# A change to a kernel

A Trainium2 kernel in raw Bass. Each change is traced through the code before it is run; then its result is given, and at the end why.

## The inputs

From the reference program:

~~~python
kernel_name = 'mk_conv_preact_d4_conv_nchw8_r4_adc212'
~~~

The reference program's inputs, by name, type and shape:

~~~text
x: float32 [2, 8, 256, 256]
L0_conv_w1: float32 [8, 256, 1024]
L0_conv_b1: float32 [8, 1024]
L0_conv_w2: float32 [8, 1024, 256]
L0_conv_b2: float32 [8, 256]
L1_conv_weight: float32 [8, 8, 3, 3]
L1_conv_bias: float32 [8]
L2_conv_w1: float32 [8, 256, 1024]
L2_conv_b1: float32 [8, 1024]
L2_conv_w2: float32 [8, 1024, 256]
L2_conv_b2: float32 [8, 256]
L3_conv_w1: float32 [8, 256, 1024]
L3_conv_b1: float32 [8, 1024]
L3_conv_w2: float32 [8, 1024, 256]
L3_conv_b2: float32 [8, 256]
~~~

## The kernel

This version passes the check below. Parts that the changes do not touch are left out, as marked.

~~~python
from contextlib import ExitStack
import concourse.bass as bass
import concourse.mybir as mybir
F32 = mybir.dt.float32
F32R = mybir.dt.float32r
ALU = mybir.AluOpType
ACT = mybir.ActivationFunctionType
AX = mybir.AxisListType
B, C, N, D, H = 2, 8, 256, 256, 1024
PART = 128
DC = D // PART
NC = N // PART
TOK = B * N
HT = H // PART
NPAIR = C // 2
LAYERS = 3
EXPERTS = LAYERS * C
BCOLS = C * HT + C * DC
GN_EPS = 1e-5
RING = 4
GROUPS = 2
SPAN = PART // GROUPS
SQUARE = 32
# ... lines 24 to 34 left out
BOTH = tuple(range(B))
HALVED = (C - 1, C)
PASSES = [(E, bs) for E in range(EXPERTS) for bs in (((0,), (1,)) if E in HALVED else (BOTH,))]
UNITS = HT * len(PASSES)
FINAL = len(PASSES) - 1
def pass_of(E, b):
    return next(p for p, (e, bs) in enumerate(PASSES) if e == E and b in bs)
def first_pass(E):
    return pass_of(E, 0)
def last_pass(E):
    return pass_of(E, B - 1)
def unit(p, t):
    return HT * p + t
# ... lines 48 to 51 left out
SPLITS = [(p, b) for p, (E, bs) in enumerate(PASSES) for b in bs]
def split_no(p, b):
    return SPLITS.index((p, b))
def evicted_by(p):
    return DC * (p + 1)
PA, PB, PC, PD = (pass_of(E, b) for E in HALVED for b in range(B))
def split_steps():
    at = {}
    for p, b in SPLITS[2:]:
        if p == PD:
            at[unit(PC, 6)] = (p, b)
        elif p != PC:
            at[unit(p - 1, (5 if p == 2 else 2) + 2 * b)] = (p, b)
    return at
# ... lines 66 to 68 left out
def split_by(E, k):
    return 8 * E + [chunk(E, i) for i in range(8)].index(k) + 1
def weight_steps():
    at = {0: [(0, 2)], 1: [(0, 3), (0, 4)], 2: [(0, 5), (0, 6)], 3: [(0, 7)]}
    for E in range(1, EXPERTS):
        p = first_pass(E) - 1
        steps = [unit(p, t) for t in range(HT)]
        if E == 1:
            steps = [3, 4, 4, 5, 5, 6, 7, 7]
        elif E == C:
            steps = [unit(q, t) for q in (PA, PB) for t in (1, 3, 5, 7)]
        elif E == C + 1:
            steps = [unit(PC, 7)] + [unit(PD, t) for t in range(1, 8)]
        for k, u in enumerate(steps):
            at.setdefault(u, []).append((E, k))
    return at
SPLIT_AT = split_steps()
WEIGHTS_AT = weight_steps()
TURNS = (11, 13, 14, 15, 25, 27, 29, 31)
# ... lines 88 to 135 stand in the diff
    parts = []
    while d < end:
        n = min(end, (d // SPAN + 1) * SPAN) - d
        parts.append((j, n, d // PART, d % PART // SPAN, d % SPAN))
        d, j = d + n, j + n
    return parts
PIECES_BACK = sum(len(rows_back(k)) for k in range(NBLK))
def blocks(q):
    b, i = divmod(q, TILES)
    return b, slice(2 * i, min(2 * i + 2, NBLK))
def tile_width(q):
    b, own = blocks(q)
    return own.stop - own.start
def build(nc, x, w1, b1, w2, b2, cw, cb, out):
    x1_dram = nc.dram_tensor("x1_scratch", (C, DP, TOK), F32, kind="Internal").ap()
    with ExitStack() as ctx:
        def sb(name, shape, dt=F32, where=ctx):
            return where.enter_context(nc.sbuf_tensor(name, shape, dt))
        def bank(name):
            return ctx.enter_context(nc.psum_tensor(name, [PART, 512], F32))
        def sem(name):
            return ctx.enter_context(nc.semaphore(name))
# ... lines 158 to 162 left out
        XT = sb("XT", [PART, DC, C, B, N])
        W1raw = sb("W1raw", [PART, DC, H])
        W2raw = sb("W2raw", [PART, HT, D])
        W1h = sb("W1h", [PART, 2, DC, H], F32R)
        W1l = sb("W1l", [PART, 2, DC, H], F32R)
        W2h = sb("W2h", [PART, 2, HT, D], F32R)
        W2l = sb("W2l", [PART, 2, HT, D], F32R)
        XN = sb("XN", [PART, DC, B, N])
        Xh = sb("Xh", [PART, 2, DC, B, N], F32R)
# ... lines 172 to 192 stand in the diff
        member = sb("member", [PART, NPAIR, 2, ROWS])
        group = sb("group", [PART, NPAIR])
        of_group = sb("of_group", [PART, NPAIR, 2])
        conv_bias = sb("conv_bias", [PART, C])
        conv_mean = sb("conv_mean", [PART, 1])
        conv_abs = sb("conv_abs", [PART, C * KS * KS])
        conv_sum = sb("conv_sum", [PART, 1])
# ... lines 200 to 207 left out
        with ExitStack() as use:
            NAT = sb("NAT", [PART, NPAIR, B, 2, NC, D], F32, use)
        with ExitStack() as use:
            XFIN = sb("XFIN", [PART, 2, DC, B, N], F32, use)
            OUTT = sb("OUTT", [PART, B, NC * D], F32, use)
        XC = sb("XC", [PART, B, NBLK, NP])
# ... lines 214 to 217 left out
        ACC = [[bank(f"ACC_{i}_{m}") for m in range(DC)] for i in range(2)]
        STAT = bank("STAT")
        TR = bank("TR")
        ROT = [ACC[1][0], ACC[1][1], ACC[0][0], ACC[0][1]]
        x_first = [sem(f"x_first{i}") for i in range(2 * B)]
        x_in = [sem(f"x_in{g}") for g in range(1, NPAIR)]
        w1_first = [sem(f"w1_first{hh}") for hh in range(2)]
        w2_first = [sem(f"w2_first{hh}") for hh in range(2)]
        w1_in, w2_in, bias_in, conv_in = sem("w1_in"), sem("w2_in"), sem("bias_in"), sem("conv_in")
        consts, diag_zero = sem("consts"), sem("diag_zero")
        in_turned = sem("in_turned")
# ... lines 229 to 236 stand in the diff
                                                 sem("g2_done"))
        evicted = sem("evicted")
        prep = sem("prep")
        x1_out, xc_in = sem("x1_out"), sem("xc_in")
        x1_last = [sem(f"x1_last{b}") for b in range(B)]
        xc_last = [sem(f"xc_last{b}") for b in range(B)]
        cst_done, pads = sem("cst_done"), sem("pads")
        cn_done, chi, clo, conv_mm, cadded = (sem("cn_done"), sem("chi"), sem("clo"), sem("conv_mm"), sem("cadded"))
        mean_fixed = sem("mean_fixed")
        x2_in = [sem(f"x2_in{b}") for b in range(B)]
        out_evac = sem("out_evac")
        final_in, final_done, final_dve = sem("final_in"), sem("final_done"), sem("final_dve")
        out_st = [sem(f"out_st{b}") for b in range(B)]
        block = ctx.enter_context(nc.Block())
# ... lines 251 to 256 stand in the diff
            return (ACC[PC % 2] + [TR])[q % BANKS]
        def w1_loaded(E):
            return 16 * min(E, C - 1) + 16 * GROUPS * max(E + 1 - C, 0)
        def w2_columns(w, E):
            return w.rearrange("p t (c g i) -> p (t c) g i", c=DC, g=GROUPS)
        def w2_stored(w, E):
            if E < C or E == EXPERTS - 1:
# ... lines 264 to 271 left out
        def same_slot(p):
            E, bs = PASSES[p]
            return [pass_of(E - 2, b) for b in bs] if E >= 2 else []
        @block.sync
        def _(sp):
# ... lines 277 to 280 left out
            def load_squares(g, e):
                for b in range(B):
                    for k in range(NSQ):
                        own = x[b, 2 * g + e, 0, SQUARE * k:SQUARE * (k + 1)]
                        runs = bass.AP(tensor=own.tensor, offset=own.offset,
# ... lines 286 to 288 left out
            def load_biases():
                for f in range(LAYERS):
# ... lines 291 to 293 left out
            def load_w1(E):
                f, e = divmod(E, C)
                wait(sp, wlo, split_by(E - 1, 3) if E else 0)
# ... lines 297 to 302 left out
            def load_w2(E):
                f, e = divmod(E, C)
                wait(sp, wlo, 8 * E)
# ... lines 306 to 326 left out
            def load_conv():
# ... lines 328 to 332 left out
                sp.dma_start(conv_bias[:], cb.unsqueeze(0).broadcast_to([PART, C])).then_inc(conv_in, 16)
            def store_x1(e, bs, done):
                sp.wait_ge(evicted, evicted_by(pass_of(e, bs[-1])))
                cols = slice(bs[0] * N, (bs[-1] + 1) * N)
                rows = x1_dram[e, :, cols].rearrange("r (b n) -> r b n", n=N)
                for i, b in enumerate(bs):
                    sp.dma_start(rows[1:D + 1, i].rearrange("(c p) n -> p c n", p=PART), XT[:, :, e, b]
                                 ).then_inc(done, 16)
                    sp.dma_start(rows[D + 1:DP, i], XT[PART - 1:PART, DC - 1, e, b].unsqueeze(1)
                                 .broadcast_to([1, DP - D - 1, N])).then_inc(done, 16)
                sp.dma_start(rows[0:1], XT[0:1, 0, e, bs[0]:bs[-1] + 1]).then_inc(done, 16)
# ... lines 344 to 352 left out
            def give_back(q):
                b, own = blocks(q)
                sp.wait_ge(cadded, q + 1)
                for j, n, c, g, i in rows_back(own.start):
                    sp.dma_start(XT[GROUPS * i + g:GROUPS * (i + n):GROUPS, c, :, b],
                                 XC[j * C:(j + n) * C, b, own.start, 1:N + 1]).then_inc(x2_in[b], 16)
            for E in range(3, C + 1):
                store_x1(E - 3, BOTH, x1_out)
                load_w1(E)
                for e in READ_BACK.get(E, ()):
                    load_xc(e, BOTH, x1_out, 80 * (E - 2), xc_in)
# ... lines 364 to 369 left out
            store_x1(C - 2, BOTH, x1_out)
            load_xc(C - 2, BOTH, x1_out, 80 * (C - 1), xc_in)
# ... lines 372 to 384 left out
            def store_out(e, b, n):
# ... lines 386 to 394 left out
                for k in range(NSQ):
                    own = out[b, e, 0, run * k:run * (k + 1)]
                    runs = bass.AP(tensor=own.tensor, offset=own.offset,
# ... lines 398 to 413 left out
        def _(pool):
            nc.gpsimd.memset(ident[:], 0.0).then_inc(diag_zero, 1)
            nc.gpsimd.memset(ones_mean[:], 1.0 / PART).then_inc(consts, 1)
            nc.gpsimd.memset(half[:], -0.5).then_inc(consts, 1)
# ... lines 418 to 421 left out
                                    pattern=[[-1, PART]], channel_multiplier=1).then_inc(consts, 1)
            pool.wait_ge(diag_zero, 3)
            for kw in range(KS):
                nc.gpsimd.affine_select(out=diag[:, kw], in_=diag[:, kw], compare_op=ALU.not_equal, fill=1.0,
                                        base=C * (1 - kw), pattern=[[-1, C], [-C, ROWS]], channel_multiplier=1
                                        ).then_inc(consts, 1)
            nc.gpsimd.affine_select(out=member[:], in_=member[:], compare_op=ALU.not_equal, fill=1.0, base=0,
# ... lines 429 to 438 stand in the diff
                nc.gpsimd.tensor_copy(XC[:, b, :, 0:1], XC[:, b, :, 1:2]).then_inc(pads, 1)
                nc.gpsimd.tensor_copy(XC[:, b, :, NP - 1:NP], XC[:, b, :, N:N + 1]).then_inc(pads, 1)
                pool.wait_ge(pads, 2 + 2 * b)
            def normalise_tile(q):
                b, own = blocks(q)
                if q == 0:
                    pool.wait_ge(prep, 5 + KS + KS * (KS + 2))
                wait(pool, conv_mm, q - CRING + 1)
                nc.gpsimd.tensor_scalar(CN[:, q % CRING, 0:tile_width(q)], XC[:, b, own], CST[:, b:b + 1],
                                        CST[:, B + b:B + b + 1], ALU.mult, ALU.add).then_inc(cn_done, 1)
            for J in range(NJOBS):
                rstd(J)
                if J == 0:
                    pool.wait_ge(bias_in, 16 * 2 * LAYERS)
                    nc.gpsimd.tensor_copy(bias2_apart[:].rearrange("r (i g) -> r g i", g=GROUPS),
                                          bias2_rows[:].rearrange("r (g i) -> r g i", g=GROUPS)).then_inc(bias_moved, 1)
# ... lines 455 to 461 stand in the diff
        def _(act):
            def x_evac(i):
                e, b = divmod(i, B)
                act.wait_ge(in_tr, i + 1)
                if i < 4:
                    act.wait_ge(bn_done, i + 1)
                src = bank_of(i)
                nc.scalar.activation(XT[:, :, e, b], src[:].rearrange("p (c n) -> p c n", c=DC), ACT.Copy
                                     ).then_inc(in_evac_act, 1)
            def w_hi(E, k):
                par, free = E % 2, HT * (last_pass(E - 2) + 1) if E >= 2 else 0
                k = chunk(E, k)
                if k < 4:
                    hh, c = divmod(k, DC)
# ... lines 476 to 479 left out
                    wait(act, g1_done, free)
                    at = slice(hh * 512, hh * 512 + 512)
                    dst, src = W1h[:, par, c, at], W1raw[:, c, at]
                else:
# ... lines 484 to 487 left out
                    wait(act, g2_done, free)
                    at = slice(2 * (k - 4), 2 * (k - 4) + 2)
                    dst, src = w2_stored(W2h[:, par, at], E), w2_columns(W2raw[:, at], E)
                nc.scalar.activation(dst, src, ACT.Copy).then_inc(whi, 1)
            def x_hi(p, b):
                E = PASSES[p][0]
                par = E % 2
                act.wait_ge(xn_done, split_no(p, b) + 1)
                if E >= 2:
                    act.wait_ge(g1_done, HT * (pass_of(E - 2, b) + 1))
                nc.scalar.activation(Xh[:, par, :, b], XN[:, :, b], ACT.Copy).then_inc(xhi, 1)
            def gelu(u):
                p, t = divmod(u, HT)
                E, n = PASSES[p][0], width(p)
                f, e = divmod(E, C)
                act.wait_ge(g1_done, u + 1)
                wait(act, hlo, u - 1)
                act_of_layer = ACT.Gelu if f == LAYERS - 1 else ACT.Gelu_apprx_tanh
                col = HT * e + t
                nc.scalar.activation(HR[:, u % 2, 0:n], G1[u % 2][:, 0:n], act_of_layer,
                                     bias=BT1[:, f, col:col + 1]).then_inc(gelu_done, 1)
                act.wait_ge(gelu_done, u + 1)
                wait(act, g2_done, u - RING + 1)
                nc.scalar.activation(Hh[:, u % RING, 0:n], HR[:, u % 2, 0:n], ACT.Copy
                                     ).then_inc(hhi, 1)
            def conv_high(q):
                b, own = blocks(q)
                w = tile_width(q)
                if q == 0:
# ... lines 517 to 523 stand in the diff
            def give_back(q):
                b, own = blocks(q)
                if own.stop - own.start < 2:
                    return
                act.wait_ge(cadded, q + 1)
                for j, n, c, g, i in rows_back(own.stop - 1):
                    nc.scalar.dma_start(XT[GROUPS * i + g:GROUPS * (i + n):GROUPS, c, :, b],
                                        XC[j * C:(j + n) * C, b, own.stop - 1, 1:N + 1]).then_inc(x2_in[b], 16)
            for e in range(2):
# ... lines 533 to 539 stand in the diff
                w_hi(0, k)
            for b in range(B):
                x_hi(0, b)
            act.wait_ge(bias_tr, LAYERS + 2)
            nc.scalar.activation(BT1[:], TR[:, 0:LAYERS * C * HT].rearrange("p (f c) -> p f c", f=LAYERS), ACT.Copy
                                 ).then_inc(bias1_t, 1)
# ... lines 546 to 548 left out
            for u in range(UNITS):
                p, t = divmod(u, HT)
                E = PASSES[p][0]
                if u == unit(PC, 0):
                    for q in range(B * TILES):
# ... lines 554 to 556 left out
                        if q == FIRST["round"]:
                            x_hi(PC, 0)
# ... lines 559 to 561 left out
                for weight in WEIGHTS_AT.get(u, ()):
# ... lines 563 to 570 left out
        def _(dve):
            def x_evac(i):
                e, b = divmod(i, B)
                dve.wait_ge(in_tr, i + 1)
                nc.vector.tensor_copy(XT[:, :, e, b], bank_of(i)[:].rearrange("p (c n) -> p c n", c=DC)
                                      ).then_inc(in_evac_dve, 1)
            def turn_in(g, i):
                e, b = divmod(i, B)
                if i == 0:
                    dve.wait_ge(x_in[g - 1], 16 * 2 * B * NSQ)
                src = NAT[:, g, b, e].rearrange("p c d -> p (c d)").rearrange("p (s c r) -> p c s r", c=DC, r=SQUARE)
# ... lines 582 to 589 stand in the diff
                            dve.wait_ge(in_turned, 2 * e - 4)
                        if of == 0:
                            dve.wait_ge(evicted, evicted_by(pass_of(e + i, b)))
                        elif of == 0.5:
# ... lines 594 to 637 stand in the diff
                k = chunk(E, k)
                if k < 4:
                    hh, c = divmod(k, DC)
                    at = slice(hh * 512, hh * 512 + 512)
                    dst, src, high = W1l[:, par, c, at], W1raw[:, c, at], W1h[:, par, c, at]
                else:
                    at = slice(2 * (k - 4), 2 * (k - 4) + 2)
                    dst, high = w2_stored(W2l[:, par, at], E), w2_stored(W2h[:, par, at], E)
                    src = w2_columns(W2raw[:, at], E)
                nc.vector.tensor_tensor(dst, src, high.bitcast(F32), ALU.subtract).then_inc(wlo, 1)
# ... lines 648 to 656 stand in the diff
                nc.vector.tensor_tensor(Xl[:, par, :, b], XN[:, :, b],
                                        Xh[:, par, :, b].bitcast(F32), ALU.subtract).then_inc(xlo, 1)
            def h_lo(u):
                n = width(u // HT)
                dve.wait_ge(hhi, u + 1)
                nc.vector.tensor_tensor(Hl[:, u % RING, 0:n], HR[:, u % 2, 0:n],
                                        Hh[:, u % RING, 0:n].bitcast(F32), ALU.subtract).then_inc(hlo, 1)
            def evict(p, bs=None):
                E, bs = PASSES[p][0], bs or PASSES[p][1]
                f, e = divmod(E, C)
                dve.wait_ge(g2_done, HT * (p + 1))
                own = slice(bs[0], bs[-1] + 1)
                cols = slice(0, width(p)) if len(bs) == len(PASSES[p][1]) else slice(bs[0] * N, (bs[-1] + 1) * N)
                for m in range(DC):
                    at = XT[:, m, e, own]
                    dst = XFIN[:, E % 2, m, own] if f == LAYERS - 1 else at
                    nc.vector.scalar_tensor_tensor(dst, acc(p, m)[:, cols].rearrange("p (b n) -> p b n", n=N),
                                                   BT2[:, f, e, m:m + 1], at, ALU.add, ALU.add).then_inc(evicted, 1)
            def turn_out(E, b):
                n = E - 2 * C
                dve.wait_ge(evicted, evicted_by(len(PASSES) - EXPERTS + E))
                wait(dve, out_st[b], stored(n))
                for c in range(DC):
                    dst = OUTT[:, b].rearrange("p (s c g o) -> p c s o g", c=DC, g=GROUPS, o=SQUARE // GROUPS)[:, c]
                    ins = nc.vector.transpose(dst, XFIN[:, E % 2, c, b].rearrange("p (i s) -> p s i", i=SQUARE))
                ins.then_inc(out_evac, 1)
            def add_final_bias():
                e = C - 1
                for m in range(DC):
# ... lines 686 to 700 stand in the diff
                nc.vector.tensor_scalar(conv_neg[:], conv_rep[:], 0.0, None, ALU.is_lt).then_inc(prep, 1)
                nc.vector.scalar_tensor_tensor(conv_abs[:], conv_out[:], -1.0, conv_out[:], ALU.mult, ALU.max,
                                               accum_out=conv_sum[:]).then_inc(prep, 1)
                for kw in range(KS):
                    nc.vector.tensor_reduce(mask[:, kw], diag[:, kw].rearrange("p c j -> p j c"), AX.X, ALU.add
                                            ).then_inc(prep, 1)
                nc.vector.tensor_reduce(group[:], member[:].rearrange("p g i j -> p g (i j)"), AX.X, ALU.add
                                        ).then_inc(prep, 1)
                dve.wait_ge(prep, 3 + KS)
                nc.vector.scalar_tensor_tensor(conv_sign[:], conv_rep[:], 0.0, conv_neg[:], ALU.is_gt, ALU.subtract
                                               ).then_inc(prep, 1)
                nc.vector.tensor_scalar(conv_mean[:], conv_sum[:], 1.0 / (C * KS * KS), None, ALU.mult
                                        ).then_inc(prep, 1)
            def bias_of_next():
                at = BT2[:, 1]
                nc.vector.tensor_tensor(at, at, conv_bias[:].unsqueeze(2).broadcast_to([PART, C, DC]), ALU.add)
            def band(kh):
# ... lines 718 to 720 left out
                for kw in range(KS):
                    nc.vector.tensor_tensor(band_tap[:, kw],
                                            sign[:, kh, kw:kw + 1].broadcast_to([PART, ROWS, C]),
                                            mask[:, kw].unsqueeze(2).broadcast_to([PART, ROWS, C]), ALU.mult
                                            ).then_inc(prep, 1)
                dve.wait_ge(prep, before + KS)
                nc.vector.tensor_tensor(band_sum[:], band_tap[:, 0], band_tap[:, 1], ALU.add).then_inc(prep, 1)
                dve.wait_ge(prep, before + KS + 1)
                nc.vector.tensor_tensor(BAND[:, kh], band_sum[:], band_tap[:, 2], ALU.add).then_inc(prep, 1)
            def conv_low(q):
# ... lines 731 to 733 left out
                nc.vector.tensor_tensor(Cl[:, q % CRING, 0:w], CN[:, q % CRING, 0:w],
                                        Ch[:, q % HRING, 0:w].bitcast(F32), ALU.subtract).then_inc(clo, 1)
            def conv_add(q):
                b, own = blocks(q)
                w = tile_width(q)
                dve.wait_ge(conv_mm, q + 1)
                at = XC[:, b, own, 1:N + 1]
                nc.vector.scalar_tensor_tensor(at, conv_bank(q)[:, 0:w * N].rearrange("p (k n) -> p k n", k=w),
                                               conv_mean[:, 0:1], at, ALU.mult, ALU.add).then_inc(cadded, 1)
            def beside_tile(q):
# ... lines 744 to 750 stand in the diff
                    deviate(LAST_JOB)
# ... lines 752 to 761 stand in the diff
                    deviate(FIRST_JOB)
# ... lines 763 to 769 stand in the diff
            for i in range(4):
# ... lines 771 to 786 stand in the diff
                x_evac(i)
            dve.wait_ge(bias1_t, 1)
            n = C * DC
            for f in range(LAYERS):
                at = LAYERS * C * HT + (f if f == 0 else LAYERS + f) * n
                nc.vector.tensor_copy(BT2[:, f], TR[:, at:at + n].rearrange("p (e m) -> p e m", e=C)).then_inc(bias2_t, 1)
            dve.wait_ge(bias2_t, LAYERS)
            for u in range(UNITS):
# ... lines 795 to 801 stand in the diff
                    for q in range(B * TILES):
                        if q + 1 < B * TILES:
                            conv_low(q + 1)
                        conv_add(q)
# ... lines 806 to 835 stand in the diff
                if u + 1 in SPLIT_AT:
                    norm(*SPLIT_AT[u + 1])
                if u in SPLIT_AT:
                    x_lo(*SPLIT_AT[u])
                if u == unit(FINAL - 1, 6):
                    add_final_bias()
                if E > 2 * C and t in (3, 5):
                    turn_out(E - 1, (t - 3) // 2)
                if u in TURNS:
                    turn_in(*divmod(TURNS.index(u) + 4 * B, 2 * B))
# ... lines 846 to 855 left out
        def _(pe):
            def x_transpose(i):
                e, b = divmod(i, B)
# ... lines 859 to 865 left out
                for c in range(DC):
                    for r in range(NC):
                        at = c * N + r * PART
                        ins = nc.tensor.transpose(dst[:, at:at + PART],
                                                  NAT[:, e // 2, b, e % 2, r, c * PART:(c + 1) * PART], ident[:])
                ins.then_inc(in_tr, 1)
            def stay_busy(n):
# ... lines 873 to 888 stand in the diff
                par, n = E % 2, width(p)
                wait(pe, gelu_done, u - 1)
                col = slice(t * PART, (t + 1) * PART)
                parts = [(w, xx, c) for c in range(DC) for w, xx in ((W1l, Xh), (W1h, Xl), (W1h, Xh))]
                if t == 0:
                    parts = [(w, Xh, c) for c in range(DC) for w in (W1l, W1h)] + [(W1h, Xl, c) for c in range(DC)]
# ... lines 895 to 898 left out
                for i, (w, xx, c) in enumerate(parts):
# ... lines 900 to 902 left out
                    ins = nc.tensor.matmul(G1[u % 2][:, 0:n], w[:, par, c, col], rhs,
                                           start=i == 0, stop=i == len(parts) - 1)
                ins.then_inc(g1_done, 1)
            def g2(u):
                p, t = divmod(u, HT)
# ... lines 908 to 911 left out
                if t == 0:
                    wait(pe, evicted, evicted_by(p - 2))
# ... lines 914 to 916 left out
                    if p == PC:
                        pe.wait_ge(cadded, B * TILES)
                high, low = Hh[:, u % RING, 0:n], Hl[:, u % RING, 0:n]
                for m in range(DC):
                    col = slice(m * PART, (m + 1) * PART)
# ... lines 922 to 924 left out
                for m in range(DC):
                    col = slice(m * PART, (m + 1) * PART)
                    ins = nc.tensor.matmul(acc(p, m), W2h[:, par, t, col], low, start=False, stop=t == HT - 1)
                ins.then_inc(g2_done, 1)
            def final_residual(b):
# ... lines 930 to 932 left out
                for r in range(NC):
                    for c in range(DC):
                        at = r * D + c * PART
                        nc.tensor.matmul(ACC[FINAL % 2][b][:, at:at + PART].rearrange("p (g i) -> p i g", g=GROUPS),
                                         XT[:, c, C - 1, b, r * PART:(r + 1) * PART], ident[:],
                                         start=r == 0 and c == 0, stop=False, is_transpose=True)
            def final_g2(u):
# ... lines 940 to 945 left out
                for b in range(B):
                    for r in range(NC):
                        own = slice(b * N + r * PART, b * N + (r + 1) * PART)
                        for i, (high, w) in enumerate(((Hh, W2l), (Hh, W2h), (Hl, W2h))):
                            ins = nc.tensor.matmul(ACC[FINAL % 2][b][:, r * D:(r + 1) * D], high[:, u % RING, own],
                                                   w[:, par, t], start=False,
                                                   stop=t == HT - 1 and r == NC - 1 and i == 2)
                    if t == HT - 1:
                        ins.then_inc(final_done, 1)
                if t < HT - 1:
                    ins.then_inc(g2_done, 1)
            def conv_tile(q):
                w = tile_width(q)
                if q == 0:
                    pe.wait_ge(prep, 5 + KS + KS * (KS + 2))
                    pe.wait_ge(evicted, evicted_by(PA))
                pe.wait_ge(chi, q + 1)
                wait(pe, cadded, q - BANKS + 1)
                parts = [(xx, ring, kh) for xx, ring in ((Ch, HRING), (Cl, CRING)) for kh in range(KS)]
                for i, (xx, ring, kh) in enumerate(parts):
                    if i == KS:
                        pe.wait_ge(clo, q + 1)
                    ins = nc.tensor.matmul(conv_bank(q)[:, 0:w * N].rearrange("p (k n) -> p k n", k=w),
                                           BAND[:, kh].rearrange("p j o -> p (j o)"),
                                           xx[:, q % ring, 0:w, kh:kh + N], start=i == 0, stop=i == len(parts) - 1)
                ins.then_inc(conv_mm, 1)
# ... lines 972 to 980 left out
            pe.wait_ge(bias_in, 16 * 2 * LAYERS)
            for f in range(LAYERS):
                nc.tensor.transpose(TR[:, f * C * HT:(f + 1) * C * HT], bias1_rows[:, f, :],
                                    ident[0:C * HT, 0:C * HT]).then_inc(bias_tr, 1)
            n = LAYERS * C * DC
            pe.wait_ge(bias_moved, 1)
            for i, rows in enumerate((bias2_rows, bias2_apart)):
                at = LAYERS * C * HT + i * n
                nc.tensor.transpose(TR[:, at:at + n], rows[:], ident[0:n, 0:n]).then_inc(bias_tr, 1)
            for i in range(4, 8):
                x_transpose(i)
            for u in range(UNITS):
                p, t = divmod(u, HT)
                E = PASSES[p][0]
                if u == unit(PC, 0):
# ... lines 996 to 998 left out
                    for q in range(1, B * TILES):
                        conv_tile(q)
                        if q == LAST["mean"]:
                            mean_over_partitions(LAST_JOB)
                        if q == LAST["mean"] + 1:
                            variance_over_partitions(LAST_JOB)
                        if q == FIRST["mean"]:
                            mean_over_partitions(FIRST_JOB)
                        if q == FIRST["mean"] + 1:
                            variance_over_partitions(FIRST_JOB)
# ... lines 1009 to 1011 left out
                elif u >= 2 and not (p == PC and t < 2):
# ... lines 1013 to 1015 left out
                for J in jobs_at("mean", u):
                    mean_over_partitions(J)
                for J in jobs_at("variance", u):
# ... lines 1019 to 1041 left out
~~~

## The check

Each version is built for the chip and then run in the instruction-level simulator with its race detector on. The run must end, and the outputs must be finite and agree with the reference within bounds. A version can fail by a data race, a semaphore race, a deadlock, NaN or inf, wrong values, a read of memory that it has not written, or a refusal by the build. The simulator fills memory that was never written with NaN and refuses most reads of bytes that still belong to an earlier tile.

## Change 1, to the kernel above

~~~diff
--- before.py
+++ after.py
@@ -88,48 +88,45 @@
 READ_BACK = {5: (0,), 6: (1, 2), 7: (3,), 8: (4, 5)}
 LAST = dict(evict=0, sums=1, aggregate=1, mean=3, eps=5, scale=6)
 FIRST = dict(sums=14, aggregate=14, mean=15, eps=16, scale=17, split=18, round=19)
-def usual(p):
-    return dict(sums=unit(p, 0), aggregate=unit(p, 1), mean=unit(p, 3), variance=unit(p, 5), eps=unit(p, 6),
-                scale=unit(p, 7))
+def usual(p, sums):
+    return dict(sums=sums, aggregate=unit(p, 1), mean=unit(p, 3), variance=unit(p, 5), eps=unit(p, 6), scale=unit(p, 7))
 JOBS = [
-    (0, BOTH, -1, {}),
-    (2, BOTH, -1, dict(early=8, sums=9, aggregate=9, mean=10, variance=11, eps=12, scale=12)),
-    (4, BOTH, -1, usual(2)),
-    (0, BOTH, 0, usual(3)),
-    (6, BOTH, -1, usual(4)),
-    (2, BOTH, 0, usual(5)),
-    (4, BOTH, 0, usual(PA)),
-    (6, (0,), 0, dict(early=unit(PA, 6), sums=unit(PB, 2), aggregate=unit(PB, 2), mean=unit(PB, 3),
-                      variance=unit(PB, 4), eps=unit(PB, 4), scale=unit(PB, 5))),
-    (6, (1,), 0, dict(early=unit(PB, 6))),
-    (0, (0,), 0.5, {}),
-    (0, (1,), 0.5, dict(sums=unit(PC, 2), aggregate=unit(PC, 2), mean=unit(PC, 4), variance=unit(PC, 5),
-                        eps=unit(PC, 5), scale=unit(PC, 5))),
-    (2, BOTH, 0.5, usual(PD)),
-    (4, BOTH, 0.5, usual(pass_of(10, 0))),
-    (6, BOTH, 0.5, usual(pass_of(12, 0))),
-    (0, BOTH, 1, usual(pass_of(14, 0))),
-    (2, BOTH, 1, usual(pass_of(16, 0))),
-    (4, BOTH, 1, usual(pass_of(18, 0))),
-    (6, BOTH, 1, usual(pass_of(20, 0))),
+    ((0,), BOTH, -1, {}),
+    ((2,), BOTH, -1, dict(early=8, sums={2: 9}, aggregate=9, mean=10, variance=11, eps=12, scale=12)),
+    ((4,), BOTH, -1, usual(2, {4: unit(2, 0)})),
+    ((6,), BOTH, -1, usual(4, {6: unit(4, 0)})),
+    ((0, 2, 4), BOTH, 0, usual(PA, {0: unit(3, 0), 2: unit(5, 0), 4: unit(PA, 0)})),
+    ((6,), (0,), 0, dict(early=unit(PA, 6), sums={6: unit(PB, 2)}, aggregate=unit(PB, 2), mean=unit(PB, 3),
+                         variance=unit(PB, 4), eps=unit(PB, 4), scale=unit(PB, 5))),
+    ((6,), (1,), 0, dict(early=unit(PB, 6))),
+    ((0,), (0,), 0.5, {}),
+    ((0,), (1,), 0.5, dict(sums={0: unit(PC, 2)}, aggregate=unit(PC, 2), mean=unit(PC, 4), variance=unit(PC, 5),
+                           eps=unit(PC, 5), scale=unit(PC, 5))),
+    ((2,), BOTH, 0.5, usual(PD, {2: unit(PD, 0)})),
+    ((4, 6), BOTH, 0.5, usual(pass_of(10, 0), {6: unit(pass_of(9, 0), 4), 4: unit(pass_of(10, 0), 0)})),
+    ((0, 2, 4), BOTH, 1, dict(sums={0: unit(pass_of(11, 0), 0), 2: unit(pass_of(13, 0), 0),
+                                    4: unit(pass_of(14, 0), 3)},
+                              aggregate=unit(pass_of(14, 0), 4), mean=unit(pass_of(14, 0), 5),
+                              variance=unit(pass_of(14, 0), 6), eps=unit(pass_of(14, 0), 7),
+                              scale=unit(pass_of(15, 0), 0))),
+    ((6,), BOTH, 1, usual(pass_of(20, 0), {6: unit(pass_of(20, 0), 0)})),
 ]
+PAIRS = 3
 NJOBS = len(JOBS)
-CONV_JOBS = {b: [J for J, (e, bs, of, _) in enumerate(JOBS) if of == 0 and b in bs] for b in range(B)}
-LAST_CONV_JOB = {b: max(CONV_JOBS[b]) for b in range(B)}
+LAST_CONV_JOB = {b: max(J for J, (_, bs, of, _) in enumerate(JOBS) if of == 0 and b in bs) for b in range(B)}
 LAST_JOB = LAST_CONV_JOB[B - 1]
 FIRST_JOB = LAST_JOB + 1
 def jobs_at(stage, u):
     return [J for J, job in enumerate(JOBS) if job[3].get(stage) == u]
+def made_by(E):
+    return (-1, 0.5, 1)[E // C]
+def place(of):
+    return (-1, 0, 0.5, 1).index(of)
 def job_of(E, b):
-    f, e = divmod(E, C)
-    of = (-1, 0.5, 1)[f]
-    return next(J for J, job in enumerate(JOBS) if job[2] == of and job[0] == e - e % 2 and b in job[1])
-def halves(J):
-    return (0,) if JOBS[J][2] == 0 else (0, 1)
-def scaled(J):
-    return sum(len(halves(j)) for j in range(J))
+    e = E % C
+    return next(J for J, job in enumerate(JOBS) if job[2] == made_by(E) and e - e % 2 in job[0] and b in job[1])
 def weighed(J):
-    return sum(len(job[1]) for job in JOBS[:J])
+    return sum(len(job[0]) * len(job[1]) for job in JOBS[:J])
 def rows_back(k):
     d, end = OUTR * k, min(OUTR * (k + 1), D)
     j = 1
@@ -172,21 +169,21 @@
         Xl = sb("Xl", [PART, 2, DC, B, N], F32R)
         ident = sb("ident", [PART, PART])
         ones_mean = sb("ones_mean", [PART, PART])
-        half = sb("half", [PART, B])
+        half = sb("half", [PART, PAIRS, B])
         gelu_table = sb("gelu_table", [PART, B])
         bias1_rows = sb("bias1_rows", [C * HT, LAYERS, PART])
         bias2_rows = sb("bias2_rows", [LAYERS * C * DC, PART])
         bias2_apart = sb("bias2_apart", [LAYERS * C * DC, PART])
         BT1 = sb("BT1", [PART, LAYERS, C * HT])
         BT2 = sb("BT2", [PART, LAYERS, C, DC])
-        BN = sb("BN", [PART, 2, B, 2, 6])
-        MV = sb("MV", [PART, B, 2])
-        NEG = sb("NEG", [PART, B])
-        DM = sb("DM", [PART, B])
-        Q = sb("Q", [PART, B])
-        VE = sb("VE", [PART, B])
-        RS = sb("RS", [PART, B])
-        ST = sb("ST", [PART, NJOBS, 2, 2 * B])
+        BN = sb("BN", [PART, NPAIR, B, 2, 6])
+        MV = sb("MV", [PART, PAIRS, B, 2])
+        DM = sb("DM", [PART, PAIRS, B])
+        SQ = sb("SQ", [PART, PAIRS, B])
+        Q = sb("Q", [PART, PAIRS, B])
+        VE = sb("VE", [PART, PAIRS, B])
+        NEG = sb("NEG", [PART, LAYERS + 1, NPAIR, 2, B])
+        RS = sb("RS", [PART, LAYERS + 1, NPAIR, B])
         CST = sb("CST", [PART, 2 * B])
         conv_rep = sb("conv_rep", [PART, C, KS * KS])
         conv_out = sb("conv_out", [PART, C * KS * KS])
@@ -229,8 +226,9 @@
         in_tr, in_evac_act, in_evac_dve = sem("in_tr"), sem("in_evac_act"), sem("in_evac_dve")
         bias_moved, bias_tr, bias1_t, bias2_t = sem("bias_moved"), sem("bias_tr"), sem("bias1_t"), sem("bias2_t")
         bn_done, mv_done, mean_mm, dm_done = sem("bn_done"), sem("mv_done"), sem("mean_mm"), sem("dm_done")
-        q_done, var_mm, ve_done, rs_done, st_done = (sem("q_done"), sem("var_mm"), sem("ve_done"), sem("rs_done"),
-                                                     sem("st_done"))
+        sq_done = sem("sq_done")
+        q_done, var_mm, ve_done, rs_done, neg_done = (sem("q_done"), sem("var_mm"), sem("ve_done"), sem("rs_done"),
+                                                     sem("neg_done"))
         whi, wlo = sem("whi"), sem("wlo")
         xn_done, xhi, xlo = sem("xn_done"), sem("xhi"), sem("xlo")
         g1_done, gelu_done, hhi, hlo, g2_done = (sem("g1_done"), sem("gelu_done"), sem("hhi"), sem("hlo"),
@@ -251,6 +249,14 @@
         def wait(eng, s, value):
             if value > 0:
                 eng.wait_ge(s, value)
+        def of_job(J, t):
+            es, bs, _, _ = JOBS[J]
+            return t[:, 0:len(es), bs[0]:bs[-1] + 1]
+        def stat(J, i):
+            return of_job(J, STAT[:, PAIRS * B * i:PAIRS * B * (i + 1)].rearrange("p (k b) -> p k b", b=B))
+        def kept(J, t):
+            es, bs, of, _ = JOBS[J]
+            return t[:, place(of), es[0] // 2:es[0] // 2 + len(es)]
         def acc(p, m):
             return ACC[p % 2][m][:, 0:width(p)]
         def conv_bank(q):
@@ -429,10 +435,10 @@
                                     pattern=[[-2, NPAIR], [-1, 2], [-C, ROWS]], channel_multiplier=1
                                     ).then_inc(consts, 1)
             def rstd(J):
-                bs = JOBS[J][1]
-                own = slice(bs[0], bs[-1] + 1)
+                es, bs, of, _ = JOBS[J]
                 pool.wait_ge(ve_done, J + 1)
-                nc.gpsimd.tensor_tensor(RS[:, own], VE[:, own], half[:, own], ALU.pow).then_inc(rs_done, 1)
+                nc.gpsimd.tensor_tensor(kept(J, RS)[:, :, bs[0]:bs[-1] + 1], of_job(J, VE), of_job(J, half), ALU.pow
+                                        ).then_inc(rs_done, 1)
             def double_edges(b):
                 pool.wait_ge(xc_in, 16 * B * (C - 1))
                 pool.wait_ge(xc_last[b], 16)
@@ -455,7 +461,7 @@
                 for b in range(B):
                     if J == LAST_CONV_JOB[b]:
                         double_edges(b)
-                        pool.wait_ge(cst_done, 2 + 2 * b)
+                        pool.wait_ge(cst_done, 3 + 3 * b)
                         for q in range(b * TILES, (b + 1) * TILES):
                             normalise_tile(q)
         @block.scalar
@@ -517,7 +523,7 @@
                     act.wait_ge(prep, 5 + KS + KS * (KS + 2))
                 if q % TILES == 0:
                     act.wait_ge(pads, 2 + 2 * b)
-                    act.wait_ge(cst_done, 2 + 2 * b)
+                    act.wait_ge(cst_done, 3 + 3 * b)
                 wait(act, conv_mm, q - HRING + 1)
                 nc.scalar.activation(Ch[:, q % HRING, 0:w], XC[:, b, own], ACT.Identity, bias=CST[:, B + b:B + b + 1],
                                      scale=CST[:, b:b + 1]).then_inc(chi, 1)
@@ -533,7 +539,7 @@
                 nc.scalar.dma_start(NAT[:, 0, 1, e], x[1, e].rearrange("(c p) d -> p c d", p=PART)
                                     ).then_inc(x_first[B * e + 1], 16)
             act.wait_ge(consts, 2)
-            nc.scalar.activation(gelu_table[:], half[:], ACT.Gelu_apprx_tanh)
+            nc.scalar.activation(gelu_table[:], half[:, 0], ACT.Gelu_apprx_tanh)
             for i in range(4):
                 x_evac(i)
             for k in range(2):
@@ -582,8 +588,9 @@
                 for c in range(DC):
                     ins = nc.vector.transpose(XT[:, c, 2 * g + e, b].rearrange("p (i s) -> p s i", i=SQUARE), src[:, c])
                 ins.then_inc(in_turned, 1)
-            def sums(J, channels=(0, 1)):
-                e, bs, of, steps = JOBS[J]
+            summed, fixed = [0], [0]
+            def sums(J, e, channels=(0, 1)):
+                _, bs, of, _ = JOBS[J]
                 for b in bs:
                     for i in channels:
                         if of == -1 and e >= 4:
@@ -594,44 +601,43 @@
                             dve.wait_ge(x2_in[b], 16 * PIECES_BACK)
                         elif of == 1:
                             dve.wait_ge(evicted, evicted_by(pass_of(C + e + i, b)))
-                        nc.vector.bn_stats(BN[:, J % 2, b, i], XT[:, :, e + i, b]).then_inc(bn_done, 1)
+                        nc.vector.bn_stats(BN[:, e // 2, b, i], XT[:, :, e + i, b]).then_inc(bn_done, 1)
+                        summed[0] += 1
                 if of == 0.5:
-                    dve.wait_ge(bn_done, 2 * (weighed(J) + len(bs)))
+                    dve.wait_ge(bn_done, summed[0])
                     for i in channels:
-                        at = BN[:, J % 2, bs[0]:bs[-1] + 1, i, 1:5:3]
+                        at = BN[:, e // 2, bs[0]:bs[-1] + 1, i, 1:5:3]
                         nc.vector.tensor_scalar(at, at, conv_bias[:, e + i:e + i + 1], None, ALU.add
                                                 ).then_inc(mean_fixed, 1)
+                        fixed[0] += 1
             def aggregate(J):
-                bs = JOBS[J][1]
-                dve.wait_ge(bn_done, 2 * (weighed(J) + len(bs)))
-                if JOBS[J][2] == 0.5:
-                    dve.wait_ge(mean_fixed, 2 * (J - FIRST_JOB + 1))
-                for b in bs:
-                    nc.vector.bn_aggr(MV[:, b], BN[:, J % 2, b].rearrange("p i s -> p (i s)")).then_inc(mv_done, 1)
+                es, bs, of, _ = JOBS[J]
+                dve.wait_ge(bn_done, summed[0])
+                wait(dve, mean_fixed, fixed[0])
+                for k, e in enumerate(es):
+                    for b in bs:
+                        nc.vector.bn_aggr(MV[:, k, b], BN[:, e // 2, b].rearrange("p i s -> p (i s)")).then_inc(mv_done, 1)
             def deviate(J):
-                bs = JOBS[J][1]
-                own = slice(bs[0], bs[-1] + 1)
+                es, bs, of, _ = JOBS[J]
+                mv = of_job(J, MV)
                 dve.wait_ge(mean_mm, J + 1)
-                nc.vector.tensor_scalar(NEG[:, own], STAT[:, own], -1.0, None, ALU.mult)
-                nc.vector.tensor_tensor(DM[:, own], MV[:, own, 0], STAT[:, own], ALU.subtract).then_inc(dm_done, 1)
+                nc.vector.tensor_tensor(of_job(J, DM), mv[:, :, :, 0], stat(J, 0), ALU.subtract).then_inc(dm_done, 1)
+                neg = kept(J, NEG)[:, :, :, bs[0]:bs[-1] + 1]
+                if of != 0.5:
+                    nc.vector.tensor_scalar(neg[:, :, 0], stat(J, 0), -1.0, None, ALU.mult).then_inc(neg_done, 1)
+                else:
+                    for k, e in enumerate(es):
+                        for i in range(2):
+                            ins = nc.vector.tensor_scalar(neg[:, k, i], stat(J, 0)[:, k], -1.0,
+                                                          conv_bias[:, e + i:e + i + 1], ALU.mult, ALU.add)
+                    ins.then_inc(neg_done, 1)
                 dve.wait_ge(dm_done, J + 1)
-                for b in bs:
-                    nc.vector.scalar_tensor_tensor(Q[:, b:b + 1], DM[:, b:b + 1], DM[:, b:b + 1], MV[:, b, 1:2],
-                                                   ALU.mult, ALU.add).then_inc(q_done, 1)
+                nc.vector.tensor_tensor(of_job(J, SQ), of_job(J, DM), of_job(J, DM), ALU.mult).then_inc(sq_done, 1)
+                dve.wait_ge(sq_done, J + 1)
+                nc.vector.tensor_tensor(of_job(J, Q), of_job(J, SQ), mv[:, :, :, 1], ALU.add).then_inc(q_done, 1)
             def add_eps(J):
-                bs = JOBS[J][1]
                 dve.wait_ge(var_mm, J + 1)
-                nc.vector.tensor_scalar(VE[:, bs[0]:bs[-1] + 1], STAT[:, B + bs[0]:B + bs[-1] + 1], GN_EPS, None,
-                                        ALU.add).then_inc(ve_done, 1)
-            def scale_shift(J, only=None):
-                e, bs, of, _ = JOBS[J]
-                own, shift = slice(bs[0], bs[-1] + 1), slice(B + bs[0], B + bs[-1] + 1)
-                dve.wait_ge(rs_done, J + 1)
-                for i in halves(J) if only is None else (only,):
-                    nc.vector.tensor_copy(ST[:, J, i, own], RS[:, own])
-                    bias = conv_bias[:, e + i:e + i + 1] if of == 0.5 else 0.0
-                    nc.vector.scalar_tensor_tensor(ST[:, J, i, shift], NEG[:, own], bias, RS[:, own],
-                                                   ALU.add, ALU.mult).then_inc(st_done, 1)
+                nc.vector.tensor_scalar(of_job(J, VE), stat(J, 1), GN_EPS, None, ALU.add).then_inc(ve_done, 1)
             def w_lo(E, k):
                 par = E % 2
                 dve.wait_ge(whi, 8 * E + k + 1)
@@ -648,9 +654,12 @@
             def norm(p, b):
                 E = PASSES[p][0]
                 J = job_of(E, b)
-                dve.wait_ge(st_done, scaled(J) + E % 2 + 1)
-                nc.vector.tensor_scalar(XN[:, :, b], XT[:, :, E % C, b], ST[:, J, E % 2, b:b + 1],
-                                        ST[:, J, E % 2, B + b:B + b + 1], ALU.mult, ALU.add).then_inc(xn_done, 1)
+                l, g = place(made_by(E)), E % C // 2
+                i = E % 2 if made_by(E) == 0.5 else 0
+                dve.wait_ge(neg_done, J + 1)
+                dve.wait_ge(rs_done, J + 1)
+                nc.vector.tensor_scalar(XN[:, :, b], XT[:, :, E % C, b], NEG[:, l, g, i, b:b + 1],
+                                        RS[:, l, g, b:b + 1], ALU.add, ALU.mult).then_inc(xn_done, 1)
             def x_lo(p, b):
                 par = PASSES[p][0] % 2
                 dve.wait_ge(xhi, split_no(p, b) + 1)
@@ -686,15 +695,17 @@
                     at = XT[:, m, e]
                     nc.vector.tensor_scalar(at, at, BT2[:, LAYERS - 1, e, m:m + 1], None, ALU.add).then_inc(final_in, 1)
             def to_partitions(b):
-                dve.wait_ge(st_done, scaled(LAST_CONV_JOB[b] + 1))
-                for g, J in enumerate(CONV_JOBS[b]):
-                    nc.vector.tensor_scalar(of_group[:, g, :], ST[:, J, 0, b:2 * B:B], group[:, g:g + 1], None, ALU.mult
-                                            ).then_inc(cst_done, 1) if g == NPAIR - 1 else (
-                        nc.vector.tensor_scalar(of_group[:, g, :], ST[:, J, 0, b:2 * B:B], group[:, g:g + 1], None,
-                                                ALU.mult))
-                dve.wait_ge(cst_done, 2 * b + 1)
+                dve.wait_ge(neg_done, LAST_CONV_JOB[b] + 1)
+                dve.wait_ge(rs_done, LAST_CONV_JOB[b] + 1)
+                nc.vector.tensor_tensor(of_group[:, :, 0], RS[:, place(0), :, b], group[:], ALU.mult)
+                nc.vector.tensor_tensor(of_group[:, :, 1], NEG[:, place(0), :, 0, b], group[:], ALU.mult
+                                        ).then_inc(cst_done, 1)
+                dve.wait_ge(cst_done, 3 * b + 1)
                 nc.vector.tensor_reduce(CST[:, b:2 * B:B], of_group[:].rearrange("p g s -> p s g"), AX.X, ALU.add
                                         ).then_inc(cst_done, 1)
+                dve.wait_ge(cst_done, 3 * b + 2)
+                shift = CST[:, B + b:B + b + 1]
+                nc.vector.tensor_tensor(shift, shift, CST[:, b:b + 1], ALU.mult).then_inc(cst_done, 1)
             def signs_and_means():
                 dve.wait_ge(conv_in, 16 * (C + 2))
                 dve.wait_ge(consts, 4 + KS)
@@ -744,7 +755,7 @@
                 if q == LAST["evict"]:
                     evict(PB)
                 if q == LAST["sums"]:
-                    sums(LAST_JOB, (1,))
+                    sums(LAST_JOB, C - 2, (1,))
                 if q == LAST["aggregate"]:
                     aggregate(LAST_JOB)
                 if q == LAST["mean"]:
@@ -752,10 +763,9 @@
                 if q == LAST["eps"]:
                     add_eps(LAST_JOB)
                 if q == LAST["scale"]:
-                    scale_shift(LAST_JOB)
                     to_partitions(B - 1)
                 if q == FIRST["sums"]:
-                    sums(FIRST_JOB)
+                    sums(FIRST_JOB, 0)
                 if q == FIRST["aggregate"]:
                     aggregate(FIRST_JOB)
                 if q == FIRST["mean"]:
@@ -763,7 +773,6 @@
                 if q == FIRST["eps"]:
                     add_eps(FIRST_JOB)
                 if q == FIRST["scale"]:
-                    scale_shift(FIRST_JOB)
                     norm(PC, 0)
                 if q == FIRST["split"]:
                     x_lo(PC, 0)
@@ -771,16 +780,15 @@
                 e, b = divmod(i, B)
                 dve.wait_ge(in_tr, i + 1)
                 nc.vector.bn_stats(BN[:, 0, b, e], ROT[i][:]).then_inc(bn_done, 1)
+                summed[0] += 1
             aggregate(0)
             deviate(0)
             add_eps(0)
             w_lo(0, 0)
             w_lo(0, 1)
-            scale_shift(0, 0)
             dve.wait_ge(in_evac_act, B * 2)
             for b in range(B):
                 norm(0, b)
-            scale_shift(0, 1)
             for b in range(B):
                 x_lo(0, b)
             for i in (5, 7):
@@ -795,7 +803,7 @@
                 p, t = divmod(u, HT)
                 E = PASSES[p][0]
                 for J in jobs_at("aggregate", u):
-                    if JOBS[J][3]["sums"] != u:
+                    if "early" not in JOBS[J][3]:
                         aggregate(J)
                 if u == unit(PC, 0):
                     conv_low(0)
@@ -806,30 +814,29 @@
                         beside_tile(q)
                 if t == 2 and p > 0 and p != PC:
                     evict(p - 1)
-                for J in jobs_at("sums", u):
+                for J in jobs_at("aggregate", u):
                     if "early" in JOBS[J][3]:
-                        sums(J, (1,))
+                        sums(J, JOBS[J][0][0], (1,))
                         aggregate(J)
                 h_lo(u)
                 for weight in WEIGHTS_AT.get(u, ()):
                     w_lo(*weight)
                 for J in range(NJOBS):
-                    e, bs, of, steps = JOBS[J]
+                    es, bs, of, steps = JOBS[J]
                     if steps.get("early") == u:
                         if u == 8:
                             for i in (7, 8):
                                 dve.wait_ge(*evacuated(i))
-                        sums(J, (0,))
-                    if steps.get("sums") == u and "early" not in steps:
-                        sums(J)
-                        if steps["aggregate"] == u:
-                            aggregate(J)
+                        sums(J, es[0], (0,))
+                    if "early" not in steps:
+                        for e in es:
+                            if steps.get("sums", {}).get(e) == u:
+                                sums(J, e)
                     if steps.get("mean") == u:
                         deviate(J)
                     if steps.get("eps") == u:
                         add_eps(J)
                     if steps.get("scale") == u:
-                        scale_shift(J)
                         for b in range(B):
                             if J == LAST_CONV_JOB[b]:
                                 to_partitions(b)
@@ -873,16 +880,14 @@
                 for _ in range(n):
                     nc.tensor.matmul(G1[1][:, 0:PART], ident[:], ones_mean[:], start=True, stop=True)
             def mean_over_partitions(J):
-                bs = JOBS[J][1]
-                pe.wait_ge(mv_done, weighed(J) + len(bs))
+                pe.wait_ge(mv_done, weighed(J + 1))
                 wait(pe, ve_done, J)
-                nc.tensor.matmul(STAT[:, bs[0]:bs[-1] + 1], ones_mean[:], MV[:, bs[0]:bs[-1] + 1, 0], start=True,
-                                 stop=True).then_inc(mean_mm, 1)
+                nc.tensor.matmul(stat(J, 0), ones_mean[:], of_job(J, MV)[:, :, :, 0], start=True, stop=True
+                                 ).then_inc(mean_mm, 1)
             def variance_over_partitions(J):
-                bs = JOBS[J][1]
-                pe.wait_ge(q_done, weighed(J) + len(bs))
-                nc.tensor.matmul(STAT[:, B + bs[0]:B + bs[-1] + 1], ones_mean[:], Q[:, bs[0]:bs[-1] + 1], start=True,
-                                 stop=True).then_inc(var_mm, 1)
+                pe.wait_ge(q_done, J + 1)
+                pe.wait_ge(neg_done, J + 1)
+                nc.tensor.matmul(stat(J, 1), ones_mean[:], of_job(J, Q), start=True, stop=True).then_inc(var_mm, 1)
             def g1(u):
                 p, t = divmod(u, HT)
                 E, bs = PASSES[p]
~~~

### Trace

1. The diff in order.
- `JOBS`: jobs of several pairs, `sums` now a dict per pair; 13 jobs. `scaled`, `halves` and `CONV_JOBS` go.
- Buffers: `BN` is indexed by pair; `MV, DM, SQ, Q, VE, half` get a `PAIRS` axis; `NEG, RS` become per-layer stores; `ST` goes.
- Semaphores: `sq_done` and `neg_done` are added, `st_done` goes.
- `of_job`, `stat`, `kept`: slices. `STAT` columns 0..5 hold means, 6..11 variances.
- Pool `rstd`: `VE` and `half` into `RS`. The `cst_done` target becomes 3+3b.
- ACT: same target; gelu table from `half[:, 0]`.
- DVE: `sums`, `aggregate`, `deviate`, `add_eps`, `norm` and `to_partitions` are rewritten; `scale_shift` is removed.
- DVE main loop: the test for an early or late `aggregate` changes.
- PE: mean and variance matmuls use the new slices and counts.

2. Pass numbers. `HALVED=(7,8)`, so E=0..6 are passes 0..6, PA=7, PB=8, PC=9, PD=10, and E>=9 is pass E+2. The job units are:
- Job 4 `(0,2,4)`, of 0: sums at 24, 40, 56; aggregate 57, mean 59, variance 61, eps 62, scale 63.
- Job 5: early 62, sums 66, aggregate 66, mean 67, variance 68, eps 68, scale 69.
- Job 6: early 70, the rest beside the conv tiles. Job 7 is beside the tiles too.
- Job 8: sums 74, aggregate 74, mean 76, eps 77.
- Job 9: 80..87. Job 10: sums 92 and 96, aggregate 97, eps 102.
- Job 11: sums 104, 120, 131; aggregate 132, eps 135, scale 136. Job 12: 176..183.

3. Do statistics survive in `BN` until aggregation? Job 4 keeps pairs 0, 1, 2 from units 24, 40, 56 to 57. Between them only job 3 writes, at 32, into `BN[:, 3]`. Job 11's pair 4 needs passes 14 and 15; `evict(15)` runs at unit(16,2)=130 and sums at 131. Pair 0 needs pass 11, evicted at 98, and its sums are at 104. Pair 2 needs pass 13, evicted at 114, sums at 120. The retained bytes are right.

4. Counts. `aggregate` increments `mv_done` len(es)*len(bs) times; PE waits `weighed(J + 1)`, the same cumulative sum. `dm_done`, `neg_done`, `sq_done` and `q_done` rise once per job, and `deviate` runs in job order. For of 0.5 only the last `NEG` write increments, after its neighbours on the same queue, and the Trainium skill's PSUM page calls the VectorE queue strict FIFO. `cst_done` for b=0 is 1, 2, 3 and for b=1 is 4, 5, 6, matching `3 * b + 1`, `3 * b + 2` and 3+3b. These agree.

5. The `STAT` bank. The mean matmul waits `ve_done` J, so job J-1's `add_eps` has finished reading. The variance matmul waits `q_done` and `neg_done`, so both DVE readers of `stat(J, 0)` are done. `start=True` clears bits and not data, and nothing accumulates across matmuls. No PSUM conflict. DM takes one PSUM input and one SBUF input, which is legal.

6. Arithmetic. `norm` gives (x + NEG)*RS, equal to the old scale and shift. For of 0.5, `NEG` holds conv_bias minus mean per channel, read with i = E % 2. In `to_partitions`, shift becomes (sum of NEG*group)*(sum of RS*group); with one group per row this equals the old product. `RS[:, place(0), :, b]` has pairs 0..2 from job 4 and pair 3 from job 5 or 6. Right.

7. `scale_shift` carried `dve.wait_ge(rs_done, J + 1)` once per job. Who now orders DVE's next write of `VE` after Pool's read of it? Pool reads `of_job(J, VE)` in `rstd(J)` and then raises `rs_done`. DVE writes in `add_eps(J+1)`, behind `dve.wait_ge(var_mm, J + 2)`. The remaining waits on `rs_done` are in `norm` and `to_partitions`.
- J=0: `norm(0,b)` waits 1 before `add_eps(1)` at 12.
- J=1: E=2 has its split at unit 13, so norm at 12 waits 2; `add_eps(2)` is at 22.
- J=2: E=4, norm at 25; `add_eps(3)` at 38.
- J=3: E=6, norm at 41; `add_eps(4)` at 62.
- J=4: eps at 62. At unit 63 the scale stage calls `to_partitions` only for J equal to `LAST_CONV_JOB`, which is 5 or 6. Nothing waits there.

8. Does a norm between 62 and 68 wait for `rs_done` 5? Pass 8 (E=7, b=1) is split at unit(7,4)=60, so its norm runs at 59 and waits for job 3, `rs_done` 4. Passes 9 and 10 come in the conv phase or later. So `add_eps(5)` at 68 has seen only `rs_done` 4.

9. Is there a path through another engine? `var_mm` 6 comes from PE, which waited on `mv_done`, `q_done`, `neg_done` (DVE) and `ve_done` (DVE). None comes from Pool after `rstd(4)`. Pool itself, after `rstd(4)`, goes to `rstd(5)` and waits `ve_done` 6, which is `add_eps(5)`'s own increment. It raises nothing else in between, since `double_edges` belongs to jobs 5 and 6. ACT and SP therefore have nothing newer from Pool to pass on.

10. The bytes. Job 4 reads `VE[:, 0:3, 0:2]`. Job 5 writes `VE[:, 0:1, 0:1]`. They overlap at pair 0, batch 0. Pool's read and DVE's write have no order between them: a write after read across engines. In time they lie about six units apart, but no semaphore states it. Separate engines synchronise only through semaphores, as the Trainium skill's architecture page says.

11. The later jobs. J=5 and J=6 are waited in `to_partitions`, J=7 in `norm(PC, 0)`, J=8 in the norm of PD at 77, J=9 at unit 89 before 102, J=10 by the norms of E=12 before 135, and J=11 by those of E=16 from 137. Only job 4 to job 5 is open.

12. The main loop. Does job 8 aggregate after its sums? At the top of unit 74 `if "early" not in JOBS[J][3]: aggregate(J)` runs, since job 8 has no "early". `sums(8, 0)` comes further down the same unit. The old code had `if JOBS[J][3]["sums"] != u` at the top and `if steps["aggregate"] == u` after the sums. Now `bn_aggr` reads `BN[:, 0, 1]`, still holding job 4's statistics of pair 0, batch 1, from unit 24. They are finite and written, but from before the convolution. E=8 and E=9 of batch 1 are normalised with a stale mean and variance, so values go wrong at the end. The other jobs without "early" have their last sums in a unit before their aggregate.

13. Weighing. There are two faults. The unordered `VE` accesses are met at unit 68, during the run and under the race detector. The stale aggregation of job 8 starts at 74. The race is independent of data and schedule as a missing edge, so the forecast is a data race on `VE`, with wrong values behind it if the detector were silent.

Verdict before the run: it fails with a data race (chance of passing: 3 in 100).

### Result

The version failed with a data race.

~~~text
RaceCondition: Single-core race (core 0)
WRITE(VE) without proper synchronization with prior op READ(VE) which is Pool instruction #21, but this WRITE is only synchronized with Pool instructions through #20.
Prior Instruction I-449 :  PL TensorTensor wait:S[ve_done]>=5 out=[dt.float32@RS_set+8:[[32, 128], [1, 6]]] in=[dt.float32@VE_set:[[6, 128], [1, 6]], dt.float32@half_set:[[6, 128], [1, 6]]] op=AluOpType.pow  update:S[rs_done]++1
Current Instruction I-3147 : DVE TensorScalarPtr wait:S[var_mm]>=6 out=[dt.float32@VE_set:[[6, 128], [1, 1]]] in=[dt.float32@STAT_set+6:[[512, 128], [1, 1]], 0.00001] op0=AluOpType.add reverse0=False op1=AluOpType.bypass reverse1=False apply_transpose=False is_tensor_scalar_addr=False is_scalar_tensor_tensor=False is_tensor_tensor_scan=False negate_second_output=False  update:S[ve_done]++1
~~~

## Trying a fix

Trace steps 7 to 10 found it: Pool #21 (I-449) is `rstd(4)`, reading `VE` after `ve_done` 5; I-3147 is `add_eps(5)`, writing after `var_mm` 6 without `rs_done` 5. Supply that wait at the write. Step 12's early aggregation of job 8 needs a later unit.

~~~diff
--- before.py
+++ after.py
@@ -101,5 +101,5 @@
     ((6,), (1,), 0, dict(early=unit(PB, 6))),
     ((0,), (0,), 0.5, {}),
-    ((0,), (1,), 0.5, dict(sums={0: unit(PC, 2)}, aggregate=unit(PC, 2), mean=unit(PC, 4), variance=unit(PC, 5),
+    ((0,), (1,), 0.5, dict(sums={0: unit(PC, 2)}, aggregate=unit(PC, 3), mean=unit(PC, 4), variance=unit(PC, 5),
                            eps=unit(PC, 5), scale=unit(PC, 5))),
     ((2,), BOTH, 0.5, usual(PD, {2: unit(PD, 0)})),
@@ -638,4 +638,5 @@
             def add_eps(J):
                 dve.wait_ge(var_mm, J + 1)
+                wait(dve, rs_done, J)
                 nc.vector.tensor_scalar(of_job(J, VE), stat(J, 1), GN_EPS, None, ALU.add).then_inc(ve_done, 1)
             def w_lo(E, k):
~~~

Each `add_eps(J)` now follows `rstd(J-1)`, whose own input `ve_done` J is already posted. Pool raises `rs_done` 6 before batch 0's tiles and 7 before the wait of `to_partitions(1)`, so no cycle appears. Job 8 aggregates at unit 75, after its sums at 74 and before its mean at 76. The remaining risk is another fault that the race hid, in ordering, left-out lines or values. Chance of passing: 85 in 100.

The patched version passed the check.

The run confirms that the patched version has neither the race nor wrong values; it was not run on a chip. The patch cures the race: for job 5 `wait(dve, rs_done, J)` adds the missing edge, and for the other jobs it repeats order already there. A wait after job 4's scale step would also do. No run tested the job 8 hunk alone.

## Why change 1 failed

In the passing kernel `add_eps` had no wait on Pool either. `scale_shift(J)`, called for every job before the next job's `add_eps`, carried `dve.wait_ge(rs_done, J + 1)`. The deciding rule is the check's, and the Trainium skill's architecture overview agrees: engines synchronise only through semaphores, and unsynchronised access is a hazard. On a chip the order is likewise unenforced. Damage needs Pool to lag about six units, so actual harm is unclear and not run.

The trace in hindsight. Steps 7 to 10 decided it: they found the lost wait, the missing path and the overlapping bytes.

Step 7 is false in "once per job": `scale_shift(0, 0)` and `scale_shift(0, 1)` make it twice for job 0. The finding does not depend on it.

The first result settles the open edge from job 4 to job 5. It does not show step 12's fault, which the code supports: at unit 74 job 8 aggregates before `sums(8, 0)`, so batch 1 gets job 4's statistics of pair 0. Its effect was not run alone. The patched version does not have it: `aggregate=unit(PC, 3)` moves the call to the top of unit 75, after the sums at 74 and ahead of the mean at 76.

To carry over. When a change removes a per-job consumer that also waited on another engine, list every job whose shared buffer is rewritten next and find the wait that still covers the other engine's read. When the tests that place the aggregations in the loop are rewritten, check that each job's aggregation still follows its last sums, also where both fall within the same unit.
